# A change to a kernel

A Trainium2 kernel in raw Bass. Each change is traced through the code before it is run; then its result is given, and at the end why.

## The inputs

From the reference program:

~~~python
kernel_name = 'mk_lm_tower_d1_tok_ids512_r4_daef56'
~~~

The reference program's inputs, by name, type and shape:

~~~text
x: int32 [16, 256]
fside_BS_position: float32 [16, 256]
L0_tok_embeddings: float32 [3072, 128]
L0_tok_centers: float32 [3072]
L0_tok_log_variances: float32 [3072]
L0_attn_W_DQ: float32 [128, 64]
L0_attn_W_UQ: float32 [64, 256]
L0_attn_W_QR: float32 [64, 256]
L0_attn_W_DKV: float32 [128, 128]
L0_attn_W_UK: float32 [128, 64]
L0_attn_W_UV: float32 [128, 128]
L0_attn_W_KR: float32 [128, 64]
L0_attn_W_VR: float32 [128, 512]
L0_attn_W_O: float32 [512, 128]
L0_attn_q_ln_w: float32 [64]
L0_attn_kv_ln_w: float32 [128]
L0_attn_q_head_norm_w: float32 [64]
L0_attn_k_head_norm_w: float32 [64]
L0_ffn_w1: float32 [64, 128, 256]
L0_ffn_b1: float32 [64, 256]
L0_ffn_w2: float32 [64, 256, 128]
L0_ffn_b2: float32 [64, 128]
L0_ffn_router_w: float32 [128, 64]
L0_ffn_router_b: float32 [64]
~~~

## The kernel

This version passes the check below. Parts that the changes do not touch are left out, as marked.

~~~python
from contextlib import ExitStack
import numpy as np
import concourse.bass as bass
from concourse import mybir
F32 = mybir.dt.float32
F32R = mybir.dt.float32r
I32 = mybir.dt.int32
ACT = mybir.ActivationFunctionType
ALU = mybir.AluOpType
AX = mybir.AxisListType
P = 128
BATCH, SEQ, DIM = 16, 256, 128
TOKENS = BATCH * SEQ
TILES = TOKENS // P
CENTERS = 3072
CHUNKS = CENTERS // P
TOPK = 10
CHR_JUMP = 2.0
HEADS, KV, HD, DN, DR = 8, 2, 64, 32, 32
GROUP = HEADS // KV
LQ, LKV = 64, 128
EXPERTS, HIDDEN, ACTIVE = 64, 256, 42
DROPPED = EXPERTS - ACTIVE
RMS_EPS = 1e-6
LN_EPS = 1e-5
# ... lines 26 to 34 stand in the diff
def after(eng, sem, value):
    if not isinstance(value, int) or value > 0:
        eng.wait_ge(sem, value)
def hold(eng, sem, value):
    eng.wait_ge(sem, value)
    if not isinstance(value, int):
        eng.nop(nofuse=True)
def chained(eng, sem, done):
    count = [done]
    def link(instruction):
        instruction.then_inc(sem, 1)
        count[0] = count[0] + 1
        hold(eng, sem, count[0])
    return link
def in_pairs(eng, step, n, body=2):
    for t in range(body):
        step(t, t)
# ... lines 52 to 100 stand in the diff
        def sem(name):
            return ctx.enter_context(nc.semaphore(name))
        tok_rows = sb("tok_rows", [TILES, P], I32)
# ... lines 104 to 181 stand in the diff
            dve.tensor_copy(tok_f[:], tok_rows[:]).then_inc(posf, 1)
            dve.wait_ge(posf, 1)
            dve.scalar_tensor_tensor(out=abs_rows[:], in0=tok_f[:], scalar=CHR_JUMP, in1=pos_rows[:],
# ... lines 185 to 242 stand in the diff
        chosen = sem("chosen")
        turned = sem("turned")
# ... lines 245 to 324 stand in the diff
                    pe.wait_ge(copied, t * PARTS + (k + 1))
                    for c in range(PC):
# ... lines 327 to 339 stand in the diff
        x_t = sb("x_t", [P, 2, P])
        junk = sb("junk", [P, LQ + LKV])
        ps_x = ctx.enter_context(nc.psum_tensor("ps_x", [P, 2, 512], F32))
        ps_c = ctx.enter_context(nc.psum_tensor("ps_c", [P, 2, 512], F32))
        var_eps = sem("var_eps")
        rooted = sem("p_rooted")
        rstd_ready = sem("rstd_ready")
        normed = sem("normed")
        turned = sem("p_turned")
        x_copied = sem("x_copied")
        projected = sem("projected")
        c_copied = sem("c_copied")
        squared = sem("p_squared")
        block = ctx.enter_context(nc.Block(name="project"))
        @block.scalar
        def _(act):
            act.wait_ge(var_eps, 1)
            act.activation(root[:], shifted[:], ACT.Sqrt).then_inc(rooted, 1)
            def latents(t, b):
                act.wait_ge(projected, t + 1)
                act.activation(c_raw[:, t, :], ps_c[:, b, 0:C_COLS], ACT.Copy).then_inc(c_copied, 1)
                act.wait_ge(c_copied, t + 1)
                after(act, squared, t)
                act.activation(junk[:, C_Q:C_KV], c_raw[:, t, C_Q:C_KV], ACT.Square, accum_out=ss[:, t, 0:1])
                act.activation(junk[:, C_KV:C_KR], c_raw[:, t, C_KV:C_KR], ACT.Square, accum_out=ss[:, t, 1:2]
                               ).then_inc(squared, 1)
            def step(t, b):
                act.wait_ge(turned, t + 1)
                act.activation(x_t[:, b, :], ps_x[:, b, 0:P], ACT.Copy).then_inc(x_copied, 1)
                if not isinstance(t, int) or t >= 1:
                    latents(t - 1, 1 - b)
            in_pairs(act, step, TILES)
            latents(TILES - 1, 1)
# ... lines 373 to 378 stand in the diff
            def add_residual(t):
                dve.wait_ge(c_copied, t + 1)
                dve.tensor_tensor(h[:, t, :], h[:, t, :], c_raw[:, t, C_RES:C_COLS], ALU.add)
            def step(t, b):
                after(dve, turned, t - 1)
                dve.tensor_scalar(xn[:, b, :], h[:, t, :], mv[:, t, 0:1], rstd[:, bass.ds(t, 1)], ALU.subtract,
                                  ALU.mult).then_inc(normed, 1)
                if not isinstance(t, int) or t >= 2:
                    add_residual(t - 2)
            in_pairs(dve, step, TILES)
            add_residual(TILES - 2)
# ... lines 390 to 399 stand in the diff
                after(pe, x_copied, t - 1)
                pe.transpose(ps_x[:, b, 0:P], xn[:, b, :], ident[:]).then_inc(turned, 1)
                if not isinstance(t, int) or t >= 1:
                    product(t - 1, 1 - b)
            in_pairs(pe, step, TILES)
            product(TILES - 1, 1)
def heads(nc, ident, w_q, w_kv, cos2, sin2, c_raw, ss, qk, v_all, hs):
    with ExitStack() as ctx:
        def sb(name, shape, dt=F32):
            return ctx.enter_context(nc.sbuf_tensor(name, shape, dt))
        def sem(name):
            return ctx.enter_context(nc.semaphore(name))
        mean_sq = sb("mean_sq", [P, 2, TILES])
        root = sb("h_root", [P, 2, TILES])
        rms = sb("rms", [P, 2, TILES])
        cn = sb("cn", [P, 2, LQ + LKV])
        c_t = sb("c_t", [P, 2, 2 * P])
        turned_cos = sb("turned_cos", [P, NH, DR])
        turned_sin = sb("turned_sin", [P, NH, DR])
        sq = sb("sq", [P, NH, HD])
        ps_ct = ctx.enter_context(nc.psum_tensor("ps_ct", [P, 2, 512], F32))
        ps_q = ctx.enter_context(nc.psum_tensor("ps_q", [P, 2, 512], F32))
        ps_kv = ctx.enter_context(nc.psum_tensor("ps_kv", [P, 2, 512], F32))
# ... lines 423 to 426 left out
        turned = sem("c_turned")
# ... lines 428 to 431 left out
        block = ctx.enter_context(nc.Block(name="heads"))
        half = DR // 2
        @block.scalar
        def _(act):
            act.wait_ge(mean_ready, 2)
            act.activation(root[:], mean_sq[:], ACT.Sqrt).then_inc(rooted, 1)
            def copy_out(t, b):
                act.wait_ge(projected, t + 1)
                act.activation(qk[:, t, 0:HEADS, :], ps_q[:, b, :].rearrange("p (n d) -> p n d", d=HD), ACT.Copy)
                act.activation(qk[:, t, HEADS:NH, 0:DN], ps_kv[:, b, 0:KV * DN].rearrange("p (n d) -> p n d", d=DN),
                               ACT.Copy)
                act.activation(v_all[:, t, :], ps_kv[:, b, KV * DN:KV * (DN + HD)], ACT.Copy)
                act.activation(qk[:, t, HEADS:NH, DN:HD], c_raw[:, t, C_KR:C_RES].rearrange("p (n d) -> p n d", d=DR),
                               ACT.Copy).then_inc(out_copied, 1)
            def step(t, b):
                act.wait_ge(turned, t + 1)
                act.activation(c_t[0:LQ, b, 0:P], ps_ct[0:LQ, b, 0:P], ACT.Copy)
                act.activation(c_t[:, b, P:2 * P], ps_ct[:, b, P:2 * P], ACT.Copy).then_inc(c_copied, 1)
                if not isinstance(t, int) or t >= 1:
                    copy_out(t - 1, 1 - b)
# ... lines 452 to 454 left out
        def _(dve):
# ... lines 456 to 459 left out
            dve.reciprocal(rms[:], root[:]).then_inc(rms_ready, 1)
            dve.wait_ge(rms_ready, 1)
            def rope(t, b):
                dve.wait_ge(out_copied, t + 1)
                link = chained(dve, rope_step, t * 3)
                x = qk[:, t, :, DN:HD]
                cos = cos2[:, b:b + 1, :].broadcast_to([P, NH, DR])
                sin = sin2[:, b:b + 1, :].broadcast_to([P, NH, DR])
# ... lines 468 to 474 left out
            def step(t, b):
                after(dve, turned, t - 1)
                dve.tensor_scalar(cn[:, b, 0:LQ], c_raw[:, t, C_Q:C_KV], rms[:, 0, bass.ds(t, 1)], None, ALU.mult)
                dve.tensor_scalar(cn[:, b, LQ:], c_raw[:, t, C_KV:C_KR], rms[:, 1, bass.ds(t, 1)], None, ALU.mult
                                  ).then_inc(normed, 1)
                if not isinstance(t, int) or t >= 2:
                    rope(t - 2, b)
# ... lines 482 to 485 left out
        def _(pe):
            def product(t, b):
# ... lines 488 to 493 left out
            def step(t, b):
                pe.wait_ge(normed, t + 1)
                if not isinstance(t, int) or t >= 2:
                    hold(pe, c_copied, t - 1)
                pe.transpose(ps_ct[0:LQ, b, 0:P], cn[:, b, 0:LQ], ident[:])
                pe.transpose(ps_ct[:, b, P:2 * P], cn[:, b, LQ:], ident[:]).then_inc(turned, 1)
                if not isinstance(t, int) or t >= 1:
                    product(t - 1, 1 - b)
            in_pairs(pe, step, TILES)
            product(TILES - 1, 1)
def attend(nc, h, ident, causal, w_out, k_scale, qk, v_all, hs, mv):
    UNITS = 2 * BATCH
    with ExitStack() as ctx:
        def sb(name, shape, dt=F32):
            return ctx.enter_context(nc.sbuf_tensor(name, shape, dt))
        def sem(name):
            return ctx.enter_context(nc.semaphore(name))
# ... lines 511 to 524 left out
        ps_s = ctx.enter_context(nc.psum_tensor("ps_s", [P, HEADS, SEQ], F32))
        ps_p = ctx.enter_context(nc.psum_tensor("ps_p", [P, HEADS, P], F32))
        ps_qy = ctx.enter_context(nc.psum_tensor("ps_qy", [P, GROUP, P], F32))
        ps_ko = ctx.enter_context(nc.psum_tensor("ps_ko", [P, GROUP, P], F32))
# ... lines 529 to 547 left out
        block = ctx.enter_context(nc.Block(name="attend"))
# ... lines 549 to 552 left out
        def _(act):
# ... lines 554 to 561 left out
            def copy_o(u):
                act.wait_ge(mixed, u + 1)
                act.activation(o_t[:], ps_ko[:], ACT.Copy).then_inc(o_copied, 1)
            def exps(u, r):
                keys = (r % 2 + 1) * P
                act.wait_ge(max_ready, u + 1)
                for n in range(HEADS):
                    last = act.activation(sm[:, r, n, 0:keys], sm[:, r, n, 0:keys], ACT.Exp,
                                          bias=neg_max[:, r, n:n + 1], accum_out=rowsum[:, r, n:n + 1])
                last.then_inc(exp_done, 1)
            def step(u, r):
                copy_qk(u, r)
                if not isinstance(u, int) or u >= 2:
                    copy_o(u - 2)
                exps(u, r)
# ... lines 577 to 580 left out
        def _(pool):
            pool.wait_ge(rms_ready, 1)
            def norm_qk(u, r):
# ... lines 584 to 588 left out
                pool.tensor_copy(v_s[:, s, q, :], v_all[:, u, :]).then_inc(qk_normed, 1)
# ... lines 590 to 595 left out
            def step(u, r):
                norm_qk(u, r)
                if not isinstance(u, int) or u >= 1:
                    norm_weights(u - 1, (r - 1) % 4)
# ... lines 600 to 602 left out
        def _(dve):
            dve.tensor_scalar(mean_sq[:], hs[:], 1.0 / HD, RMS_EPS, ALU.mult, ALU.add).then_inc(mean_ready, 1)
            dve.wait_ge(rooted, 1)
            dve.reciprocal(rms[:], mean_sq[:]).then_inc(rms_ready, 1)
# ... lines 607 to 609 left out
            def invert(u, r):
                dve.wait_ge(exp_done, u + 1)
                dve.reciprocal(rinv[:, r, :], rowsum[:, r, :]).then_inc(rinv_ready, 1)
            def mask(u, r):
# ... lines 614 to 617 left out
                dve.tensor_tensor(sm[:, r, :, q * P:(q + 1) * P], ps_s[:, :, q * P:(q + 1) * P],
                                  causal[:].unsqueeze(1).broadcast_to([P, HEADS, P]), ALU.add).then_inc(masked, 1)
# ... lines 620 to 622 left out
            def add_y(u):
                link = chained(dve, mv_step, u * 2)
# ... lines 625 to 630 left out
            def step(u, r):
                old = not isinstance(u, int) or u >= 2
                if old:
                    first = blocks_before(u - 2, r)
# ... lines 635 to 650 left out
        def _(pe):
            def turn_p(u, r, count, k):
# ... lines 653 to 655 left out
                for n in range(HEADS):
                    last = pe.transpose(ps_p[:, n, :], sm[:, r, n, k * P:(k + 1) * P], ident[:])
                last.then_inc(p_turned, 1)
# ... lines 659 to 668 left out
            def mix(u, r, count):
                q, s = r % 2, r // 2 % 2
                pe.wait_ge(p_copied, count + q + 1)
                for g in range(KV):
                    for k in range(q + 1):
                        last = pe.matmul(ps_ko[g * HD:(g + 1) * HD, :, :], v_s[:, s, k, g * HD:(g + 1) * HD],
                                         p_t[:, k, g * GROUP:(g + 1) * GROUP, :], start=(k == 0), stop=(k == q))
                last.then_inc(mixed, 1)
            def score(u, r):
# ... lines 678 to 680 left out
                for j in range(GROUP):
                    for g in range(KV):
                        at = slice(g * HD, (g + 1) * HD)
                        last = pe.matmul(ps_s[:, g * GROUP + j, 0:(q + 1) * P], q_t[at, j, :],
                                         k_t[at, s, 0:(q + 1) * P], start=True, stop=True)
                last.then_inc(scored, 1)
            def project_out(u):
                pe.wait_ge(o_copied, u + 1)
                for j in range(GROUP):
                    last = pe.matmul(ps_qy[:, 0, :], o_t[:, j, :], w_out[:, j, :], start=(j == 0),
                                     stop=(j == GROUP - 1))
                last.then_inc(y_ready, 1)
            def step(u, r):
                old = not isinstance(u, int) or u >= 2
                if old:
                    first = blocks_before(u - 2, r)
# ... lines 697 to 714 left out
def route(nc, h, ident, ones_row, router_rev, router_b_rev, mv, rstd, x_hi, x_lo, comb_t):
    with ExitStack() as ctx:
        def sb(name, shape, dt=F32):
            return ctx.enter_context(nc.sbuf_tensor(name, shape, dt))
        def sem(name):
            return ctx.enter_context(nc.semaphore(name))
# ... lines 721 to 732 left out
        left = sb("left", [P, EXPERTS])
# ... lines 734 to 742 left out
        ps_c = ctx.enter_context(nc.psum_tensor("r_ps_c", [P, 2, 512], F32))
        loads = sem("r_loads")
# ... lines 745 to 748 left out
        turned = sem("r_turned")
# ... lines 750 to 761 left out
        block = ctx.enter_context(nc.Block(name="route"))
        def cols(t):
            return bass.ds(t * P, P)
        @block.sync
        def _(sp):
            sp.dma_start(rw[:], router_rev).then_inc(loads, 16)
            sp.dma_start(rb[:], router_b_rev.rearrange("(a n) -> a n", a=1)).then_inc(loads, 16)
        @block.scalar
        def _(act):
# ... lines 771 to 777 left out
            def first_exp(t, b):
                act.wait_ge(max_ready, t + 1)
                act.activation(e1[:, b, :], ps_l[:, b, 0:EXPERTS], ACT.Exp, bias=neg_max[:, b, :],
                               accum_out=s1[:, b, :]).then_inc(exp_one, 1)
# ... lines 782 to 788 left out
            def step(t, b):
                copy_x(t, b)
                if not isinstance(t, int) or t >= 2:
                    copy_pair(t - 2, b)
                first_exp(t, b)
                second_exp(t, b)
# ... lines 795 to 798 left out
        def _(pool):
            def step(t, b):
                pool.wait_ge(hi_ready, t + 1)
                pool.tensor_tensor(x_lo[:, cols(t)], x_s[:, b, :], x_hi[:, cols(t)].bitcast(F32), ALU.subtract
                                   ).then_inc(x_used, 1)
            in_pairs(pool, step, TILES)
        @block.vector
        def _(dve):
# ... lines 807 to 819 left out
            def choose(t, b):
                link = chained(dve, top_step, t * STEPS)
# ... lines 822 to 843 left out
            STEPS = 1 + 2 * 3 + 1 + 3
            norm(0, 0)
            def step(t, b):
                probabilities(t, b)
                choose(t, b)
# ... lines 849 to 870 left out
            def step(t, r):
                b = r % 2
                pe.wait_ge(normed, t + 1)
                after(pe, hi_ready, t - 1)
                pe.transpose(ps_x[:, b, 0:P], xn[:, b, :], ident[:]).then_inc(turned, 1)
                logit(t, b)
                if not isinstance(t, int) or t >= 2:
                    turn_pair(t - 2, b)
# ... lines 879 to 881 left out
def experts(nc, h, ident, pair_ident, x_hi, x_lo, comb_t, w1, b1, w2, b2_rev, out):
    LAG = 4
    STEPS = 2 * EXPERTS
    RING = LAG
# ... lines 886 to 889 left out
        def sb(name, shape, dt=F32):
            return ctx.enter_context(nc.sbuf_tensor(name, shape, dt))
        def sem(name):
            return ctx.enter_context(nc.semaphore(name))
# ... lines 894 to 908 left out
        ps_h = ctx.enter_context(nc.psum_tensor("f_ps_h", [P, 2, HC, GT], F32))
        ps_c = ctx.enter_context(nc.psum_tensor("f_ps_c", [P, 2, GT], F32))
# ... lines 911 to 927 left out
        block = ctx.enter_context(nc.Block(name="experts"))
# ... lines 929 to 934 left out
            def load(in_sweep, r):
                sp.dma_start(w_raw[:, r, 0, :], w1[in_sweep]).then_inc(w_in[r], 16)
                sp.dma_start(w_raw[:, r, 1, :].rearrange("p (c n) -> p c n", c=HC),
                             w2[in_sweep].rearrange("(c p) n -> p c n", p=P)).then_inc(w_in[r], 16)
# ... lines 939 to 1102 left out
    half = DR // 2
    inv_freq = 1.0 / 500000.0 ** (np.arange(0, DR, 2, dtype=np.float32) / DR)
    freqs = np.outer(np.arange(SEQ, dtype=np.float32), inv_freq)
    cos, sin = np.cos(freqs).astype(np.float32), np.sin(freqs).astype(np.float32)
# ... lines 1107 to 1134 left out
~~~

## The check

Each version is built for the chip and then run in the instruction-level simulator with its race detector on. The run must end, and the outputs must be finite and agree with the reference within bounds. A version can fail by a data race, a semaphore race, a deadlock, NaN or inf, wrong values, a read of memory that it has not written, or a refusal by the build. The simulator fills memory that was never written with NaN and refuses most reads of bytes that still belong to an earlier tile.

## Change 1, to the kernel above

~~~diff
--- before.py
+++ after.py
@@ -26,9 +26,13 @@
 MARK = -3.0e38
 MASKED = -1.0e30
 GT = 512
-SWEEP_TOKENS = 2 * GT
+GROUPS = 2
+SWEEP_TOKENS = GROUPS * GT
 SWEEPS = TOKENS // SWEEP_TOKENS
 WRING = 4
+PARTS = 2
+CLASSES = 4
+LOADS_OF_ATTENTION = 7 + 6 * KV + 4
 C_Q, C_KV, C_KR, C_COLS = 0, LQ, LQ + LKV, LQ + LKV + KV * DR + DIM
 C_RES = C_COLS - DIM
 NH = HEADS + KV
@@ -52,49 +56,110 @@
     with eng.Fori(1, n // body) as i:
         for b in range(body):
             step(i * body + b, b)
+def in_range(t, n):
+    return not isinstance(t, int) or 0 <= t < n
 def lm_tower(nc, tok, pos, emb, centers, logvar, w_dq, w_uq, w_qr, w_dkv, w_uk, w_uv, w_kr, w_vr, w_o,
              q_ln, kv_ln, q_hn, k_hn, w1, b1, w2, b2_rev, router_rev, router_b_rev, rope_cos, rope_sin, out):
+    comb_rows = nc.dram_tensor("comb_rows", [EXPERTS, TOKENS], F32, kind="Internal").ap()
     with ExitStack() as whole:
         def keep(name, shape, dt=F32):
             return whole.enter_context(nc.sbuf_tensor(name, shape, dt))
         h = keep("h", [P, TILES, DIM])
         ident = keep("ident", [P, P])
+        ones_row = keep("ones_row", [1, P])
         pair_ident = keep("pair_ident", [P, EXPERTS])
-        ones_row = keep("ones_row", [1, P])
-        causal = keep("causal", [P, P])
-        npos = keep("npos", [P, TILES])
-        w_latent = keep("w_latent", [P, LQ + LKV + KV * DR + DIM])
-        w_q = keep("w_q", [LQ, GROUP, KV, HD])
-        w_kv = keep("w_kv", [P, KV * DN + KV * HD])
-        w_out = keep("w_out", [P, GROUP, DIM])
-        k_scale = keep("k_scale", [P, 1])
-        cos2 = keep("cos2", [P, SEQ // P, DR])
-        sin2 = keep("sin2", [P, SEQ // P, DR])
         mv = keep("mv", [P, TILES, 2])
         rstd = keep("rstd", [P, TILES])
-        setup(nc, tok, pos, w_dq, w_uq, w_qr, w_dkv, w_uk, w_uv, w_kr, w_vr, w_o, q_ln, kv_ln, q_hn, k_hn,
-              rope_cos, rope_sin, ident, pair_ident, ones_row, causal, npos, w_latent, w_q, w_kv, w_out, k_scale,
-              cos2, sin2)
-        embed(nc, emb, centers, logvar, h, ident, npos, mv)
-        with ExitStack() as mid:
-            qk = mid.enter_context(nc.sbuf_tensor("qk", [P, TILES, HEADS + KV, HD], F32))
-            v_all = mid.enter_context(nc.sbuf_tensor("v_all", [P, TILES, KV * HD], F32))
-            ss = mid.enter_context(nc.sbuf_tensor("ss", [P, TILES, 2], F32))
-            hs = mid.enter_context(nc.sbuf_tensor("hs", [P, TILES, HEADS + KV], F32))
-            with ExitStack() as first:
-                c_raw = first.enter_context(nc.sbuf_tensor("c_raw", [P, TILES, C_COLS], F32))
-                project(nc, h, ident, w_latent, mv, rstd, c_raw, ss)
-                heads(nc, ident, w_q, w_kv, cos2, sin2, c_raw, ss, qk, v_all, hs)
-            attend(nc, h, ident, causal, w_out, k_scale, qk, v_all, hs, mv)
+        with ExitStack() as attention:
+            def part(name, shape, dt=F32):
+                return attention.enter_context(nc.sbuf_tensor(name, shape, dt))
+            w = {
+                "latent": part("w_latent", [P, C_COLS]),
+                "q": part("w_q", [LQ, GROUP, KV, HD]),
+                "kv": part("w_kv", [P, KV * DN + KV * HD]),
+                "out": part("w_out", [P, GROUP, DIM]),
+                "q_in": part("wq_in", [LQ, GROUP, KV, HD]),
+                "kv_in": part("wkv_in", [P, KV * DN + KV * HD]),
+                "vr_in": part("vr_in", [P, GROUP, KV, HD]),
+                "qln": part("qln", [LQ, 1]),
+                "kvln": part("kvln", [P, 1]),
+                "hn": part("hn", [P, 2]),
+                "k_scale": part("k_scale", [P, 1]),
+                "cos": part("cos2", [P, SEQ // P, DR]),
+                "sin": part("sin2", [P, SEQ // P, DR]),
+            }
+            causal = part("causal", [P, P])
+            w_loaded = attention.enter_context(nc.semaphore("w_loaded"))
+            with ExitStack() as tower:
+                flag = tower.enter_context(nc.sbuf_tensor("flag", [1, 1], I32))
+                e = embed_buffers(nc, tower)
+                npos = tower.enter_context(nc.sbuf_tensor("npos", [P, TILES], F32))
+                def load_weights(sp):
+                    return load_attention(sp, w, w_loaded, w_dq, w_uq, w_qr, w_dkv, w_uk, w_uv, w_kr, w_vr, w_o,
+                                          q_ln, kv_ln, q_hn, k_hn, rope_cos, rope_sin)
+                setup(nc, tok, pos, centers, logvar, emb, e, ident, pair_ident, ones_row, causal, npos)
+                embed(nc, e, h, ident, npos, mv, flag, False, load_weights)
+                embed(nc, e, h, ident, npos, mv, flag, True, None)
+            with ExitStack() as mid:
+                qk = mid.enter_context(nc.sbuf_tensor("qk", [P, TILES, NH, HD], F32))
+                v_all = mid.enter_context(nc.sbuf_tensor("v_all", [P, TILES, KV * HD], F32))
+                ss = mid.enter_context(nc.sbuf_tensor("ss", [P, TILES, 2], F32))
+                hs = mid.enter_context(nc.sbuf_tensor("hs", [P, TILES, NH], F32))
+                with ExitStack() as first:
+                    c_raw = first.enter_context(nc.sbuf_tensor("c_raw", [P, TILES, C_COLS], F32))
+                    project(nc, h, ident, w, w_loaded, mv, rstd, c_raw, ss)
+                    heads(nc, ident, w["q"], w["kv"], w["cos"], w["sin"], c_raw, ss, qk, v_all, hs)
+                attend(nc, h, ident, causal, w["out"], w["k_scale"], qk, v_all, hs, mv)
         with ExitStack() as last:
             x_hi = last.enter_context(nc.sbuf_tensor("x_hi", [P, TOKENS], F32R))
             x_lo = last.enter_context(nc.sbuf_tensor("x_lo", [P, TOKENS], F32R))
             comb_t = last.enter_context(nc.sbuf_tensor("comb_t", [P, TOKENS], F32R))
+            rows_out = last.enter_context(nc.semaphore("rows_out"))
             route(nc, h, ident, ones_row, router_rev, router_b_rev, mv, rstd, x_hi, x_lo, comb_t)
             experts(nc, h, ident, pair_ident, x_hi, x_lo, comb_t, w1, b1, w2, b2_rev, out)
-def setup(nc, tok, pos, w_dq, w_uq, w_qr, w_dkv, w_uk, w_uv, w_kr, w_vr, w_o, q_ln, kv_ln, q_hn, k_hn,
-          rope_cos, rope_sin, ident, pair_ident, ones_row, causal, npos, w_latent, w_q, w_kv, w_out, k_scale,
-          cos2, sin2):
+def load_attention(sp, w, loaded, w_dq, w_uq, w_qr, w_dkv, w_uk, w_uv, w_kr, w_vr, w_o, q_ln, kv_ln, q_hn, k_hn,
+                   rope_cos, rope_sin):
+    def load(to, source):
+        sp.dma_start(to, source).then_inc(loaded, 16)
+        issued.append(to)
+    issued = []
+    half = DR // 2
+    load(w["latent"][:, C_Q:C_KV], w_dq)
+    load(w["latent"][:, C_KV:C_KR], w_dkv)
+    load(w["latent"][:, C_KR:C_RES], w_kr)
+    load(w["kv_in"][:, 0:KV * DN], w_uk)
+    load(w["kv_in"][:, KV * DN:], w_uv)
+    load(w["qln"][:], q_ln.rearrange("(p a) -> p a", a=1))
+    load(w["kvln"][:], kv_ln.rearrange("(p a) -> p a", a=1))
+    for g in range(KV):
+        heads_of = slice(g * GROUP, (g + 1) * GROUP)
+        cols = slice(heads_of.start * DN, heads_of.stop * DN)
+        wide = slice(heads_of.start * HD, heads_of.stop * HD)
+        rows = slice(g * HD, (g + 1) * HD)
+        load(w["vr_in"][:, :, g, :], w_vr[:, wide].rearrange("k (j d) -> k j d", d=HD))
+        load(w["out"][rows, :, :], w_o[wide, :].rearrange("(j d) n -> d j n", d=HD))
+        load(w["q_in"][:, :, g, 0:DN], w_uq[:, cols].rearrange("k (j n) -> k j n", n=DN))
+        load(w["q_in"][:, :, g, DN:HD], w_qr[:, cols].rearrange("k (j n) -> k j n", n=DR))
+        load(w["hn"][rows, 0:1], q_hn.rearrange("(p a) -> p a", a=1))
+        load(w["hn"][rows, 1:2], k_hn.rearrange("(p a) -> p a", a=1))
+    for c in range(2):
+        at = slice(c * half, (c + 1) * half)
+        load(w["cos"][:, :, at], rope_cos.rearrange("(t p) d -> p t d", p=P))
+        load(w["sin"][:, :, at], rope_sin[c].rearrange("(t p) d -> p t d", p=P))
+    assert len(issued) == LOADS_OF_ATTENTION
+def embed_buffers(nc, ctx):
+    def sb(name, shape):
+        return ctx.enter_context(nc.sbuf_tensor(name, shape, F32))
+    return {
+        "cent": sb("cent", [P, CENTERS]),
+        "neg_prec": sb("neg_prec", [P, CENTERS]),
+        "table": sb("table", [P, CHUNKS, DIM]),
+        "z": sb("z", [P, 4, CENTERS]),
+        "gauss": sb("gauss", [P, 4, CENTERS]),
+        "gauss_t": sb("gauss_t", [P, PARTS, CHUNKS // PARTS, P]),
+        "loads": ctx.enter_context(nc.semaphore("e_loads")),
+    }
+def setup(nc, tok, pos, centers, logvar, emb, e, ident, pair_ident, ones_row, causal, npos):
     with ExitStack() as ctx:
         def sb(name, shape, dt=F32):
             return ctx.enter_context(nc.sbuf_tensor(name, shape, dt))
@@ -104,78 +169,38 @@
         pos_rows = sb("pos_rows", [TILES, P])
         tok_f = sb("tok_f", [TILES, P])
         abs_rows = sb("abs_rows", [TILES, P])
-        wq_in = sb("wq_in", [LQ, GROUP, KV, HD])
-        wkv_in = sb("wkv_in", [P, KV * DN + KV * HD])
-        vr_in = sb("vr_in", [P, GROUP, KV, HD])
-        vr_t = sb("vr_t", [P, GROUP, DIM])
-        qln = sb("qln", [LQ, 1])
-        kvln = sb("kvln", [P, 1])
-        hn = sb("hn", [P, 2])
         ps_pos = ctx.enter_context(nc.psum_tensor("ps_pos", [P, 512], F32))
-        ps_vr = ctx.enter_context(nc.psum_tensor("ps_vr", [P, GROUP, P], F32))
-        ps_m = ctx.enter_context(nc.psum_tensor("ps_m", [P, 512], F32))
-        loads = sem("loads")
         rows_in = sem("rows_in")
-        out_in = sem("out_in")
         zeroed = sem("zeroed")
         masks = sem("masks")
         posf = sem("posf")
         abs_ready = sem("abs_ready")
         pos_t = sem("pos_t")
-        vr_turned = sem("vr_turned")
-        vr_copied = sem("vr_copied")
-        m_ready = sem("m_ready")
         block = ctx.enter_context(nc.Block(name="setup"))
         @block.sync
         def _(sp):
             sp.dma_start(tok_rows[:], tok.rearrange("b (t p) -> (b t) p", p=P)).then_inc(rows_in, 16)
             sp.dma_start(pos_rows[:], pos.rearrange("b (t p) -> (b t) p", p=P)).then_inc(rows_in, 16)
-            for g in range(KV):
-                sp.dma_start(vr_in[:, :, g, :], w_vr[:, g * GROUP * HD:(g + 1) * GROUP * HD]
-                             .rearrange("k (j d) -> k j d", d=HD)).then_inc(out_in, 16)
-            for g in range(KV):
-                sp.dma_start(w_out[g * HD:(g + 1) * HD, :, :],
-                             w_o[g * GROUP * HD:(g + 1) * GROUP * HD, :].rearrange("(j d) n -> d j n", d=HD)
-                             ).then_inc(out_in, 16)
-            sp.dma_start(w_latent[:, 0:LQ], w_dq).then_inc(loads, 16)
-            sp.dma_start(w_latent[:, LQ:LQ + LKV], w_dkv).then_inc(loads, 16)
-            sp.dma_start(w_latent[:, LQ + LKV:LQ + LKV + KV * DR], w_kr).then_inc(loads, 16)
-            for g in range(KV):
-                cols = slice(g * GROUP * DN, (g + 1) * GROUP * DN)
-                sp.dma_start(wq_in[:, :, g, 0:DN], w_uq[:, cols].rearrange("k (j n) -> k j n", n=DN)
-                             ).then_inc(loads, 16)
-                sp.dma_start(wq_in[:, :, g, DN:HD], w_qr[:, cols].rearrange("k (j n) -> k j n", n=DR)
-                             ).then_inc(loads, 16)
-            sp.dma_start(wkv_in[:, 0:KV * DN], w_uk).then_inc(loads, 16)
-            sp.dma_start(wkv_in[:, KV * DN:], w_uv).then_inc(loads, 16)
-            sp.dma_start(qln[:], q_ln.rearrange("(p a) -> p a", a=1)).then_inc(loads, 16)
-            sp.dma_start(kvln[:], kv_ln.rearrange("(p a) -> p a", a=1)).then_inc(loads, 16)
-            for g in range(KV):
-                sp.dma_start(hn[g * HD:(g + 1) * HD, 0:1], q_hn.rearrange("(p a) -> p a", a=1)).then_inc(loads, 16)
-                sp.dma_start(hn[g * HD:(g + 1) * HD, 1:2], k_hn.rearrange("(p a) -> p a", a=1)).then_inc(loads, 16)
-            half = DR // 2
-            for c in range(2):
-                sp.dma_start(cos2[:, :, c * half:(c + 1) * half],
-                             rope_cos.rearrange("(t p) d -> p t d", p=P)).then_inc(loads, 16)
-                sp.dma_start(sin2[:, :, c * half:(c + 1) * half],
-                             rope_sin[c].rearrange("(t p) d -> p t d", p=P)).then_inc(loads, 16)
-        n_loads = 3 + 2 * KV + 2 + 2 + 2 * KV + 4
+            for to, row in ((e["cent"], centers), (e["neg_prec"], logvar)):
+                sp.dma_start(to[:], row.rearrange("(a n) -> a n", a=1).broadcast_to([P, CENTERS])
+                             ).then_inc(e["loads"], 16)
+            sp.dma_start(e["table"][:], emb.rearrange("(c p) d -> p c d", p=P)).then_inc(e["loads"], 16)
         @block.gpsimd
         def _(pool):
             pool.memset(ident[:], 0.0).then_inc(zeroed, 1)
-            pool.memset(pair_ident[:], 0.0).then_inc(zeroed, 1)
             pool.memset(causal[:], 0.0).then_inc(zeroed, 1)
             pool.memset(ones_row[:], 1.0).then_inc(zeroed, 1)
+            pool.memset(pair_ident[:], 0.0).then_inc(zeroed, 1)
             pool.wait_ge(zeroed, 4)
             pool.affine_select(out=ident[:], in_=ident[:], compare_op=ALU.not_equal, fill=1.0, base=0,
                                pattern=[[-1, P]], channel_multiplier=1).then_inc(masks, 1)
+            pool.affine_select(out=pair_ident[:], in_=pair_ident[:], compare_op=ALU.not_equal, fill=1.0, base=0,
+                               pattern=[[-1, EXPERTS]], channel_multiplier=1).then_inc(masks, 1)
+            pool.wait_ge(masks, 2)
+            pool.affine_select(out=pair_ident[:], in_=pair_ident[:], compare_op=ALU.not_equal, fill=1.0,
+                               base=-EXPERTS, pattern=[[-1, EXPERTS]], channel_multiplier=1).then_inc(masks, 1)
             pool.affine_select(out=causal[:], in_=causal[:], compare_op=ALU.is_ge, fill=MASKED, base=0,
                                pattern=[[-1, P]], channel_multiplier=1).then_inc(masks, 1)
-            pool.affine_select(out=pair_ident[:], in_=pair_ident[:], compare_op=ALU.not_equal, fill=1.0, base=0,
-                               pattern=[[-1, EXPERTS]], channel_multiplier=1).then_inc(masks, 1)
-            pool.wait_ge(masks, 3)
-            pool.affine_select(out=pair_ident[:], in_=pair_ident[:], compare_op=ALU.not_equal, fill=1.0,
-                               base=-EXPERTS, pattern=[[-1, EXPERTS]], channel_multiplier=1).then_inc(masks, 1)
         @block.vector
         def _(dve):
             dve.wait_ge(rows_in, 32)
@@ -185,58 +210,39 @@
                                      op0=ALU.mult, op1=ALU.add).then_inc(abs_ready, 1)
             dve.wait_ge(pos_t, 1)
             dve.tensor_scalar(npos[:], ps_pos[:, 0:TILES], -1.0, None, ALU.mult)
-            dve.wait_ge(loads, 16 * n_loads)
-            dve.tensor_scalar(w_q[:], wq_in[:], qln[:, 0:1], None, ALU.mult)
-            dve.tensor_scalar(w_kv[:], wkv_in[:], kvln[:, 0:1], None, ALU.mult)
-            dve.scalar_tensor_tensor(out=k_scale[:], in0=hn[:, 0:1], scalar=float(HD) ** -0.5, in1=hn[:, 1:2],
-                                     op0=ALU.mult, op1=ALU.mult)
-            dve.wait_ge(vr_turned, 1)
-            dve.tensor_copy(vr_t[:], ps_vr[:]).then_inc(vr_copied, 1)
-            dve.wait_ge(m_ready, 1)
-            dve.tensor_copy(w_latent[:, LQ + LKV + KV * DR:], ps_m[:, 0:DIM])
         @block.tensor
         def _(pe):
             pe.wait_ge(masks, 4)
             pe.wait_ge(abs_ready, 1)
             pe.transpose(ps_pos[:, 0:TILES], abs_rows[:], ident[0:TILES, 0:TILES]).then_inc(pos_t, 1)
-            pe.wait_ge(out_in, 16 * 2 * KV)
-            for j in range(GROUP):
-                last = pe.transpose(ps_vr[:, j, :], vr_in[:, j].rearrange("k g d -> k (g d)"), ident[:])
-            last.then_inc(vr_turned, 1)
-            pe.wait_ge(vr_copied, 1)
-            for j in range(GROUP):
-                last = pe.matmul(ps_m[:, 0:DIM], vr_t[:, j, :], w_out[:, j, :], start=(j == 0), stop=(j == GROUP - 1))
-            last.then_inc(m_ready, 1)
-def embed(nc, emb, centers, logvar, h, ident, npos, mv):
-    PARTS = 2
+def embed(nc, e, h, ident, npos, mv, flag, general, load_weights):
+    RING = 4
     PC = CHUNKS // PARTS
+    kind = "g_" if general else "e_"
+    cent, neg_prec, table, z, gauss, gauss_t = (e[k] for k in ("cent", "neg_prec", "table", "z", "gauss", "gauss_t"))
     with ExitStack() as ctx:
         def sb(name, shape, dt=F32):
-            return ctx.enter_context(nc.sbuf_tensor(name, shape, dt))
+            return ctx.enter_context(nc.sbuf_tensor(kind + name, shape, dt))
         def sem(name):
-            return ctx.enter_context(nc.semaphore(name))
-        cent = sb("cent", [P, CENTERS])
-        neg_prec = sb("neg_prec", [P, CENTERS])
-        table = sb("table", [P, CHUNKS, DIM])
-        z = sb("z", [P, 2, CENTERS])
-        marked = sb("marked", [P, CENTERS])
-        gauss = sb("gauss", [P, 2, CENTERS])
-        gauss_t = sb("gauss_t", [P, PARTS, PC, P])
+            return ctx.enter_context(nc.semaphore(kind + name))
+        found = sb("found", [P, CLASSES, 8])
+        left = sb("left", [P, CLASSES, 8])
+        eighth = sb("eighth", [P, 1])
+        doubt = sb("doubt", [P, TILES])
+        doubts = sb("doubts", [P, 1])
+        ones_col = sb("ones_col", [P, 1])
         top_a = sb("top_a", [P, 8])
         top_b = sb("top_b", [P, 8])
-        wsum = sb("wsum", [P, 2])
-        rsum = sb("rsum", [P, 2])
+        wsum = sb("wsum", [P, RING])
+        rsum = sb("rsum", [P, RING])
         stats = sb("stats", [P, 6])
         mvt = sb("mvt", [P, 2])
-        ps_t = [ctx.enter_context(nc.psum_tensor(f"ps_t{k}", [P, PC, P], F32)) for k in range(PARTS)]
-        ps_h = ctx.enter_context(nc.psum_tensor("ps_h", [P, 2, 512], F32))
-        loads = sem("e_loads")
-        table_in = sem("table_in")
+        ps_t = [ctx.enter_context(nc.psum_tensor(f"{kind}ps_t{k}", [P, PC, P], F32)) for k in range(PARTS)]
+        ps_h = ctx.enter_context(nc.psum_tensor(kind + "ps_h", [P, 2, 512], F32))
         prec_exp = sem("prec_exp")
         prec = sem("prec")
         squared = sem("squared")
         z_ready = sem("z_ready")
-        z_read = sem("z_read")
         gauss_ready = sem("gauss_ready")
         sel_step = sem("sel_step")
         fin_step = sem("fin_step")
@@ -245,80 +251,128 @@
         copied = sem("copied")
         product = sem("product")
         tile_done = sem("tile_done")
-        block = ctx.enter_context(nc.Block(name="embed"))
-        @block.sync
-        def _(sp):
-            sp.dma_start(cent[:], centers.rearrange("(a n) -> a n", a=1).broadcast_to([P, CENTERS])).then_inc(loads, 16)
-            sp.dma_start(neg_prec[:], logvar.rearrange("(a n) -> a n", a=1).broadcast_to([P, CENTERS])
-                         ).then_inc(loads, 16)
-            sp.dma_start(table[:], emb.rearrange("(c p) d -> p c d", p=P)).then_inc(table_in, 16)
+        flag_step = sem("flag_step")
+        flag_summed = sem("flag_summed")
+        block = ctx.enter_context(nc.Block(name=kind + "embed"))
+        def engine_program(eng, body):
+            if not general:
+                body(eng)
+                return
+            with eng.If(eng.value_load(flag[0:1, 0:1], min_val=0, max_val=P) > 0):
+                body(eng)
+        if load_weights is not None:
+            @block.sync
+            def _(sp):
+                load_weights(sp)
         @block.scalar
         def _(act):
-            act.wait_ge(loads, 32)
-            act.activation(neg_prec[:], neg_prec[:], ACT.Exp, scale=-1.0).then_inc(prec_exp, 1)
+            def square(t, r):
+                if in_range(t, TILES):
+                    after(act, chosen, t - (RING - 1))
+                    act.activation(z[:, r, :], cent[:], ACT.Square, bias=npos[:, bass.ds(t, 1)]).then_inc(squared, 1)
+            def exponential(t, r):
+                if in_range(t, TILES):
+                    act.wait_ge(z_ready, t + 1)
+                    act.activation(gauss[:, r, :], z[:, r, :], ACT.Exp).then_inc(gauss_ready, 1)
             def copy_out(t):
-                for k in range(PARTS):
-                    act.wait_ge(turned, t * PARTS + (k + 1))
-                    after(act, product, t)
-                    act.activation(gauss_t[:, k], ps_t[k][:], ACT.Copy).then_inc(copied, 1)
-            def step(t, b):
-                after(act, z_read, t - 1)
-                act.activation(z[:, b % 2, :], cent[:], ACT.Square, bias=npos[:, bass.ds(t, 1)]).then_inc(squared, 1)
-                if not isinstance(t, int) or t >= 2:
-                    copy_out(t - 2)
-                act.wait_ge(z_ready, t + 1)
-                act.activation(gauss[:, b % 2, :], z[:, b % 2, :], ACT.Exp).then_inc(gauss_ready, 1)
-            in_pairs(act, step, TILES)
-            copy_out(TILES - 2)
-            copy_out(TILES - 1)
+                if in_range(t, TILES):
+                    for k in range(PARTS):
+                        act.wait_ge(turned, t * PARTS + (k + 1))
+                        after(act, product, t)
+                        act.activation(gauss_t[:, k], ps_t[k][:], ACT.Copy).then_inc(copied, 1)
+            def step(t, r):
+                square(t, r)
+                exponential(t - 1, (r - 1) % RING)
+                copy_out(t - 3)
+            def body(act):
+                if not general:
+                    act.wait_ge(e["loads"], 48)
+                    act.activation(neg_prec[:], neg_prec[:], ACT.Exp, scale=-1.0).then_inc(prec_exp, 1)
+                in_pairs(act, step, TILES, RING)
+                for t in range(TILES, TILES + 3):
+                    step(t, t % RING)
+            engine_program(act, body)
         @block.gpsimd
         def _(pool):
-            pool.wait_ge(prec, 1)
-            def step(t, b):
+            def step(t, r):
                 pool.wait_ge(squared, t + 1)
-                pool.tensor_tensor(z[:, b % 2, :], z[:, b % 2, :], neg_prec[:], ALU.mult).then_inc(z_ready, 1)
-            in_pairs(pool, step, TILES)
+                pool.tensor_tensor(z[:, r, :], z[:, r, :], neg_prec[:], ALU.mult).then_inc(z_ready, 1)
+            def body(pool):
+                if not general:
+                    pool.wait_ge(prec, 1)
+                in_pairs(pool, step, TILES, RING)
+            engine_program(pool, body)
         @block.vector
         def _(dve):
-            dve.wait_ge(prec_exp, 1)
-            dve.tensor_scalar(neg_prec[:], neg_prec[:], -0.5, None, ALU.mult).then_inc(prec, 1)
-            def select(t, b):
+            def quick_select(t, r):
+                link = chained(dve, sel_step, t * 6)
+                hold(dve, z_ready, t + 1)
+                if r or not isinstance(t, int):
+                    hold(dve, chosen, t)
+                of_class = z[:, r, :].rearrange("p (n c) -> p c n", c=CLASSES)
+                for c in range(CLASSES - 1):
+                    dve.max(found[:, c, :], of_class[:, c, :])
+                link(dve.max(found[:, CLASSES - 1, :], of_class[:, CLASSES - 1, :]))
+                link(dve.max(top_a[:], found[:]))
+                link(dve.match_replace(left[:], top_a[:], found[:], MARK))
+                link(dve.max(top_b[:], left[:]))
+                link(dve.tensor_reduce(eighth[:], found[:, :, 7], AX.X, ALU.max))
+                link(dve.tensor_scalar(doubt[:, bass.ds(t, 1)], eighth[:], top_b[:, TOPK - 8:TOPK - 7],
+                                       top_b[:, TOPK - 9:TOPK - 8], ALU.max, ALU.is_ge))
+                dve.wait_ge(gauss_ready, t + 1)
+                dve.scalar_tensor_tensor(out=gauss[:, r, :], in0=z[:, r, :], scalar=top_b[:, TOPK - 9:TOPK - 8],
+                                         in1=gauss[:, r, :], op0=ALU.is_ge, op1=ALU.mult,
+                                         accum_out=wsum[:, r:r + 1]).then_inc(chosen, 1)
+            def general_select(t, r):
                 link = chained(dve, sel_step, t * 5)
                 hold(dve, gauss_ready, t + 1)
-                link(dve.max(top_a[:], z[:, b, :]))
-                dve.match_replace(marked[:], top_a[:], z[:, b, :], MARK).then_inc(z_read, 1)
-                hold(dve, z_read, t + 1)
-                link(dve.max(top_b[:], marked[:]))
+                link(dve.max(top_a[:], z[:, r, :]))
+                link(dve.match_replace(z[:, r, :], top_a[:], z[:, r, :], MARK))
+                link(dve.max(top_b[:], z[:, r, :]))
                 link(dve.memset(top_b[:, TOPK - 8:8], MARK))
-                link(dve.match_replace(marked[:], top_b[:], marked[:], MARK))
-                dve.scalar_tensor_tensor(out=gauss[:, b, :], in0=marked[:], scalar=MARK, in1=gauss[:, b, :],
-                                         op0=ALU.is_le, op1=ALU.mult, accum_out=wsum[:, b:b + 1]
+                link(dve.match_replace(z[:, r, :], top_b[:], z[:, r, :], MARK))
+                dve.scalar_tensor_tensor(out=gauss[:, r, :], in0=z[:, r, :], scalar=MARK, in1=gauss[:, r, :],
+                                         op0=ALU.is_le, op1=ALU.mult, accum_out=wsum[:, r:r + 1]
                                          ).then_inc(chosen, 1)
+                hold(dve, chosen, t + 1)
+            def finish(t, r):
+                if not in_range(t, TILES):
+                    return
+                link = chained(dve, fin_step, t * 4)
                 dve.wait_ge(chosen, t + 1)
-                link(dve.reciprocal(rsum[:, b:b + 1], wsum[:, b:b + 1]))
-            def finish(t, b):
-                link = chained(dve, fin_step, t * 3)
+                link(dve.reciprocal(rsum[:, r:r + 1], wsum[:, r:r + 1]))
                 dve.wait_ge(product, t + 1)
-                link(dve.tensor_scalar(h[:, t, :], ps_h[:, b, 0:DIM], rsum[:, b:b + 1], None, ALU.mult))
+                link(dve.tensor_scalar(h[:, t, :], ps_h[:, r % 2, 0:DIM], rsum[:, r:r + 1], None, ALU.mult))
                 link(dve.bn_stats(stats[:], h[:, t, :]))
                 link(dve.bn_aggr(mvt[:], stats[:]))
                 dve.tensor_copy(mv[:, t, :], mvt[:]).then_inc(tile_done, 1)
-            def step(t, b):
-                select(t, b)
-                if not isinstance(t, int) or t >= 1:
-                    finish(t - 1, 1 - b)
-            in_pairs(dve, step, TILES)
-            finish(TILES - 1, (TILES - 1) % 2)
+                hold(dve, tile_done, t + 1)
+            def step(t, r):
+                (general_select if general else quick_select)(t, r)
+                finish(t - 2, (r - 2) % RING)
+            def body(dve):
+                if not general:
+                    dve.memset(ones_col[:], 1.0).then_inc(flag_step, 1)
+                    dve.wait_ge(prec_exp, 1)
+                    dve.tensor_scalar(neg_prec[:], neg_prec[:], -0.5, None, ALU.mult).then_inc(prec, 1)
+                in_pairs(dve, step, TILES, RING)
+                for t in (TILES - 2, TILES - 1):
+                    finish(t, t % RING)
+                if not general:
+                    dve.tensor_reduce(doubts[:], doubt[:], AX.X, ALU.max).then_inc(flag_step, 1)
+                    dve.wait_ge(flag_summed, 1)
+                    dve.tensor_copy(flag[:], ps_h[0:1, 0, 0:1])
+            engine_program(dve, body)
         @block.tensor
         def _(pe):
-            pe.wait_ge(table_in, 16)
-            def step(t, b):
+            def step(t, r):
+                b = r % 2
                 pe.wait_ge(chosen, t + 1)
                 for k in range(PARTS):
                     after(pe, copied, (t - 1) * PARTS + (k + 1))
                     for c in range(PC):
                         at = (k * PC + c) * P
-                        last = pe.transpose(ps_t[k][:, c, :], gauss[:, b, at:at + P], ident[:])
+                        last = pe.transpose(ps_t[k][:, c, :], gauss[:, r, at:at + P], ident[:])
                     last.then_inc(turned, 1)
                 after(pe, tile_done, t - 1)
                 for k in range(PARTS):
@@ -327,13 +381,27 @@
                         last = pe.matmul(ps_h[:, b, 0:DIM], gauss_t[:, k, c, :], table[:, k * PC + c, :],
                                          start=(k == 0 and c == 0), stop=(k == PARTS - 1 and c == PC - 1))
                 last.then_inc(product, 1)
-            in_pairs(pe, step, TILES)
-def project(nc, h, ident, w_latent, mv, rstd, c_raw, ss):
+            def body(pe):
+                in_pairs(pe, step, TILES, RING)
+                if not general:
+                    pe.wait_ge(flag_step, 2)
+                    pe.wait_ge(tile_done, TILES)
+                    pe.matmul(ps_h[0:1, 0, 0:1], doubts[:], ones_col[:], start=True, stop=True
+                              ).then_inc(flag_summed, 1)
+            engine_program(pe, body)
+def project(nc, h, ident, w, w_loaded, mv, rstd, c_raw, ss):
     with ExitStack() as ctx:
         def sb(name, shape, dt=F32):
             return ctx.enter_context(nc.sbuf_tensor(name, shape, dt))
         def sem(name):
             return ctx.enter_context(nc.semaphore(name))
+        vr_t = sb("vr_t", [P, GROUP, DIM])
+        ps_vr = ctx.enter_context(nc.psum_tensor("ps_vr", [P, GROUP, P], F32))
+        ps_m = ctx.enter_context(nc.psum_tensor("ps_m", [P, 512], F32))
+        vr_turned = sem("vr_turned")
+        vr_copied = sem("vr_copied")
+        m_ready = sem("m_ready")
+        w_ready = sem("w_ready")
         shifted = sb("p_shifted", [P, TILES])
         root = sb("p_root", [P, TILES])
         xn = sb("xn", [P, 2, DIM])
@@ -373,6 +441,15 @@
         @block.vector
         def _(dve):
             dve.tensor_scalar(shifted[:], mv[:, :, 1], LN_EPS, None, ALU.add).then_inc(var_eps, 1)
+            dve.wait_ge(w_loaded, 16 * LOADS_OF_ATTENTION)
+            dve.tensor_scalar(w["q"][:], w["q_in"][:], w["qln"][:, 0:1], None, ALU.mult)
+            dve.tensor_scalar(w["kv"][:], w["kv_in"][:], w["kvln"][:, 0:1], None, ALU.mult)
+            dve.scalar_tensor_tensor(out=w["k_scale"][:], in0=w["hn"][:, 0:1], scalar=float(HD) ** -0.5,
+                                     in1=w["hn"][:, 1:2], op0=ALU.mult, op1=ALU.mult)
+            dve.wait_ge(vr_turned, 1)
+            dve.tensor_copy(vr_t[:], ps_vr[:]).then_inc(vr_copied, 1)
+            dve.wait_ge(m_ready, 1)
+            dve.tensor_copy(w["latent"][:, C_RES:C_COLS], ps_m[:, 0:DIM]).then_inc(w_ready, 1)
             dve.wait_ge(rooted, 1)
             dve.reciprocal(rstd[:], root[:]).then_inc(rstd_ready, 1)
             dve.wait_ge(rstd_ready, 1)
@@ -390,10 +467,20 @@
             add_residual(TILES - 1)
         @block.tensor
         def _(pe):
+            pe.wait_ge(w_loaded, 16 * LOADS_OF_ATTENTION)
+            for j in range(GROUP):
+                last = pe.transpose(ps_vr[:, j, :], w["vr_in"][:, j].rearrange("k g d -> k (g d)"), ident[:])
+            last.then_inc(vr_turned, 1)
+            pe.wait_ge(vr_copied, 1)
+            for j in range(GROUP):
+                last = pe.matmul(ps_m[:, 0:DIM], vr_t[:, j, :], w["out"][:, j, :], start=(j == 0),
+                                 stop=(j == GROUP - 1))
+            last.then_inc(m_ready, 1)
+            pe.wait_ge(w_ready, 1)
             def product(t, b):
                 pe.wait_ge(x_copied, t + 1)
                 after(pe, c_copied, t - 1)
-                pe.matmul(ps_c[:, b, 0:C_COLS], x_t[:, b, :], w_latent[:], start=True, stop=True
+                pe.matmul(ps_c[:, b, 0:C_COLS], x_t[:, b, :], w["latent"][:], start=True, stop=True
                           ).then_inc(projected, 1)
             def step(t, b):
                 pe.wait_ge(normed, t + 1)
~~~

### Trace

1. The diff, hunk by hunk.
- Constants: GROUPS, PARTS, CLASSES and LOADS_OF_ATTENTION become module names; `SWEEP_TOKENS` keeps its value.
- `lm_tower`: nested scopes `attention`, `tower`, `mid`; a weight dict `w`; `w_loaded`; `flag`; a DRAM `comb_rows`; a semaphore `rows_out`; `embed` called twice.
- `load_attention`, `embed_buffers`: DMAs and large buffers moved out; `z` and `gauss` get four slots.
- `setup`: weight work removed, table and center loads added, Pool mask order changed.
- `embed`: ring of four, a quick selection by four classes, a doubt flag, a guarded general pass.
- `project`: takes the weight scaling, ps_vr and ps_m, and the waits vr_turned, vr_copied, m_ready, w_ready.

2. Does SBUF hold the wider rings? Kept: h 16384, ident 512, ones_row 512, pair_ident 256, mv 256, rstd 128, together 18048 bytes. Attention: latent 1536, q 2048, kv 768, out 2048, q_in 2048, kv_in 768, vr_in 2048, cos and sin 512, causal 512, small 20, together 12308. Tower: cent, neg_prec, table and gauss_t at 12288 each, z and gauss at 49152 each, npos 128, flag 4, together 147588. The sum is 177944, plus about 2 KiB of temporaries in setup or under 1 KiB in embed. The Trainium skill, on SBUF, gives about 208 KiB usable. In project: qk 81920, v_all 16384, ss 256, hs 1280, c_raw 49152 and the 30356 above make 179348, plus about 6 KiB. Both fit with room.

3. PSUM: each `ps_t` is 12*128*4 = 6144 bytes, three banks; two of them plus `ps_h` with two banks make eight. The g_ copies come after the e_ scope ends. Project has ps_vr 1, ps_m 1, ps_x 2, ps_c 2, six in all. Both fit in the eight banks.

4. Setup masks. Four memsets, `wait_ge(zeroed, 4)`; ident and the first pair select bring masks to 2; `wait_ge(masks, 2)` precedes the second pair select, which reads what the first wrote. Causal needs only zeroed. Four increments, and PE waits 4. No other increment can meet the wait of 2, since the later two are issued behind it.

5. Who writes the embed inputs? Setup issues three DMAs, each `then_inc(e["loads"], 16)`, so 48. ACT has `act.wait_ge(e["loads"], 48)`. The old PE wait on table_in is gone; does PE read `table` too early? PE waits chosen, which DVE raises after gauss_ready, which ACT raises after the 48. The chain orders it. neg_prec: ACT exp raises prec_exp, DVE scales it and raises prec, Pool waits prec. Closed.

6. Weight loads: 7 + 6*2 + 4 = 23, equal to LOADS_OF_ATTENTION, so the assertion holds and the full count is 368. DVE and PE in project both wait 368, the total, so no partial count is trusted. heads and attend read cos, q, out and k_scale in later blocks, after project's DVE has passed that wait. No DMA lands in freed memory: w outlives project.

7. Ring of z and gauss, by hand. ACT step 0: square(0). Step 1: square(1), exponential(0). Step 3: square(3), exponential(2), copy_out(0). Step 4 (r=0): `after(act, chosen, t - (RING - 1))` waits chosen 1, so tile 0's selection has read z slot 0; exp(0) fed that selection. Is gauss slot 0 free at exponential(4), ACT step 5? copy_out(0) at step 3 and copy_out(1) at step 4 waited turned through 4, so PE has transposed tile 0. Middle t=16: chosen 13 covers tile 12, the previous owner. Tail steps 32, 33, 34: exponential(31) once, copy_out 29, 30, 31. `in_range` drops the rest. Four static trips plus i=1..7 make 32 tiles. No hazard.

8. Does the lag deadlock? DVE step t needs exponential(t), at ACT step t+1, behind square(t+1) waiting chosen t-2 and copy_out(t-3) of step t. The latter needs PE step t-3, which needs tile_done t-4, raised by finish(t-5) at DVE step t-3. Then finish(t-2) needs product t-1, from copy_out(t-2) in ACT step t+1, whose exponential(t) needs only squared t+1 and Pool. Every wait points to earlier work. At t=31 the tail steps supply copy_out(29) to (31) for finish(29), then the two trailing finishes. No cycle.

9. ps_h and gauss_t. PE writes bank t%2 after `after(pe, tile_done, t - 1)`, so finish(t-2) has read it. gauss_t is rewritten after product t, ps_t after copied. rsum and wsum have four slots against a lag of two.

10. DVE chains. Quick links: last class max, max, match_replace, max, reduce, tensor_scalar: 6, equal to `t * 6`. General: 5. Finish: reciprocal, scale, stats, aggr: 4. top_b of tile t is read by the final instruction that raises chosen; the next tile does `hold(dve, chosen, t)`, skipped only at static t=0. eighth and found are consumed by linked instructions. Three class maxes carry no increment; the fourth on the same queue does. The Trainium skill calls VectorE's queue strict FIFO and says a held wait, or one intervening op, removes the stale read; the `link` wait follows all four. Closed.

11. Selection values. top_b holds ranks 9 to 16 of the 32 candidates: index 1 is the 10th, index 2 the 11th. Could a class hide a ninth member of the top ten? Then its eighth is at least the 10th, so `max(eighth, 11th) >= 10th` gives doubt 1. A tie at the boundary also gives 1. Without doubt exactly ten elements pass is_ge. The classes interleave 3072 centers into 768 each. With evenly spaced centers ties are plausible, so the general pass may well run.

12. Flag: ones_col raises flag_step to 1, doubts to 2; PE waits 2 and tile_done 32, so bank 0 is no longer read, then a K=128, 1x1 matmul with start set. DVE waits flag_summed and copies at most 128.0 to int32. The write carries no increment; the next embed is another Block, and setup's npos copy likewise rests on the block boundary. On whether `value_load` and `If` take this form on every engine, the printed lines decide nothing further; all four engines branch on one value, so they agree.

13. General pass: match_replace rewrites z in place, after `hold(dve, gauss_ready, t + 1)`, so exp has read z. The slot is refilled after chosen. Each overwrite of z is linked. neg_prec is already scaled and its initialisation is skipped. h and mv are rewritten whole. Semaphores have the g_ prefix and start new counts.

14. Project: PE transposes four blocks into ps_vr, DVE copies after vr_turned, PE multiplies after vr_copied, DVE copies into latent and raises w_ready, PE waits it before any product. Engines never share a bank unordered. ACT meanwhile waits var_eps, raised before DVE's long wait, so no cycle. DVE reaches rooted afterwards.

15. comb_rows and rows_out have no reader in printed lines; nothing waits on them. The three-dimensional operands of `dve.max` and `match_replace` on `found` are flat contiguous 32 elements; the Trainium skill does not give a limit on them.

16. Weighing: no race, count error or cycle was found. The riskiest new access is the refill of z slot r by square(t), closed by `after(act, chosen, t - (RING - 1))`. Residual risk lies in the builder's acceptance of the strided and three-dimensional selection operands and of the branch. The forecast is a pass.

Verdict before the run: it passes the check (chance of passing: 84 in 100).

### Result

The version passed the check.

## Why change 1 passed

A near version deadlocked:

~~~text
DeadlockException: Deadlock detected!
simulate(): machine quiescent with 5 timeline(s) still parked — deadlock:
  Core 0: PL waits for an instruction of its own.
  The program has branches, so an instruction said to be still to come may never run.
  Core 0: PL is stuck at I-72 (RegisterMove, just before kernel.py:200): masks (Sem104) is 2 and must be >= 3. PL I-70 (TensorScalarAffineSelect, kernel.py:200) would add 1, but comes 1 instruction after this wait, on the same engine; 1 more instruction would add to it.
[cut]
~~~

From that version to this one:

~~~diff
--- before.py
+++ after.py
@@ -197,5 +197,5 @@
             pool.affine_select(out=pair_ident[:], in_=pair_ident[:], compare_op=ALU.not_equal, fill=1.0, base=0,
                                pattern=[[-1, EXPERTS]], channel_multiplier=1).then_inc(masks, 1)
-            pool.wait_ge(masks, 3)
+            pool.wait_ge(masks, 2)
             pool.affine_select(out=pair_ident[:], in_=pair_ident[:], compare_op=ALU.not_equal, fill=1.0,
                                base=-EXPERTS, pattern=[[-1, EXPERTS]], channel_multiplier=1).then_inc(masks, 1)
@@ -213,5 +213,5 @@
         @block.tensor
         def _(pe):
-            pe.wait_ge(masks, 2)
+            pe.wait_ge(masks, 4)
             pe.wait_ge(abs_ready, 1)
             pe.transpose(ps_pos[:, 0:TILES], abs_rows[:], ident[0:TILES, 0:TILES]).then_inc(pos_t, 1)
~~~

The tightest place is the Pool program in `setup`. The causal select was moved behind the wait that guards the second select on `pair_ident`. Only two selects that increment `masks` now stand ahead of that wait: the one on `ident` and the first one on `pair_ident`. `pool.wait_ge(masks, 2)` equals that count, so it can be met. Both of its increments come from Pool, and the other two stand behind it.

The near version kept `pool.wait_ge(masks, 3)`, the count of the old order, in which the causal select came before the wait. Its message matches: Pool is stuck, `masks` "is 2 and must be >= 3", and I-70 "would add 1, but comes 1 instruction after this wait, on the same engine"; "1 more instruction would add to it". Those two are the second pair select and the causal select. The rule comes from the message and the code: a wait cannot be met by an increment that the same engine issues only after that wait.

The near diff also has `pe.wait_ge(masks, 4)` where 2 stood. All four selects supply that 4. The message does not blame the PE wait; a version differing in that line alone is not shown.

On a chip. No chip run of this version is shown, and a pass in the simulator leaves that open.

The trace in hindsight. The forecast was right. Step 4 closed the deciding place: two selects before `wait_ge(masks, 2)` and four increments for PE. Step 16 instead ranked the refill of z as the riskiest access; that refill is also sound, but no run shown broke it.

Step 8 is false in "needs PE step t-3, which needs tile_done t-4". copy_out(t-3) takes from PE step t-3 only `turned`, raised before that step's `after(pe, tile_done, t - 1)`. Its product wait reaches PE step t-4, hence tile_done t-5, raised by finish(t-6). The absence of a cycle stands. Step 2 puts project's own buffers at about 6 KiB; the printed ones add up to 5120 bytes, and the fit stands.

Steps 12 and 15 left the branch form and the three-dimensional operands open; the pass settles that the build accepts them. Whether the general branch ran is not shown.

To carry over. When an instruction that increments a semaphore is moved across a wait on that semaphore in the same engine's program, recount the increments that stand ahead of the wait: where only that engine increments the semaphore, by 1 each time, the wait's value may not be above that count, and it must still cover the earlier instruction that the guarded one depends on.
